# A change to a kernel

A Trainium2 kernel in Tile. Each change is traced through the code before it is run; then its result is given, and at the end why.

## The inputs

From the reference program:

~~~python
kernel_name = 'mk_gnn_preln_d2_gnn_r8_32da44'
~~~

The reference program's inputs, by name, type and shape:

~~~text
x: float32 [6250, 64]
src: int32 [200000]
dst: int32 [200000]
edge_attr_64: float32 [200000, 64]
L0_gnn_W: float32 [64, 64]
L0_gnn_b: float32 [64]
L1_gnn_msg_W1: float32 [192, 64]
L1_gnn_msg_b1: float32 [64]
L1_gnn_msg_W2: float32 [64, 64]
L1_gnn_msg_b2: float32 [64]
L1_gnn_upd_W1: float32 [128, 64]
L1_gnn_upd_b1: float32 [64]
L1_gnn_upd_W2: float32 [64, 64]
L1_gnn_upd_b2: float32 [64]
~~~

## The kernel

This version passes the check below. Parts that the changes do not touch are left out, as marked.

~~~python
from contextlib import ExitStack
import concourse.bass as bass
import concourse.tile as tile
from concourse import bass_isa, mybir
from concourse.bass import ds
from concourse.masks import make_identity
from concourse._compat import with_exitstack
F32 = mybir.dt.float32
BF16 = mybir.dt.bfloat16
F16 = mybir.dt.float16
I32 = mybir.dt.int32
I16 = mybir.dt.int16
AF = mybir.ActivationFunctionType
ALU = mybir.AluOpType
AX = mybir.AxisListType
PSUM = bass.MemoryType.PSUM
DRAM = bass.MemoryType.DRAM
DVE = mybir.EngineType.DVE
P = 128
J = 8
CE = P * J
RP, RB, RI = 125, 16, 100
G = 4
GS = 192
NS = 21
SJ = 30
SE = P * SJ
CAP = 128
RW_ = 72
# ... lines 30 to 48 left out
):
    nc = tc.nc
    N, D = x.shape
    (E,) = src.shape
    NQ = N // P
    LAST = N - NQ * P
    Q = NQ + 1
    NP = (Q + 1) * P
    C = -(-E // CE)
    TAIL = E - CE
    DONE = ((C - 1) * CE - TAIL) // J
    assert 0 < LAST < P and E > CE and ((C - 1) * CE - TAIL) % J == 0
    EB = NS * SE
    CD = -(-(E - EB) // CE)
    DDONE = (EB + (CD - 1) * CE - TAIL) // J
    assert EB < TAIL and (EB + (CD - 1) * CE - TAIL) % J == 0
    assert RP * RB * RI == E
    NB = -(-(Q * P // G) // P)
    PW = P // (2 * G)
    KA, KB = Q * G, Q * 2 * G
    EPS = 1e-5
    NG = 7
    STEPS = NG + 2
    groups = [(q, min(4, Q - q)) for q in range(0, Q, 4)]
    def reach(e):
        return e * N // E - 48
# ... lines 75 to 101 left out
    const = ctx.enter_context(tc.tile_pool(name="const", bufs=1))
    dram = ctx.enter_context(tc.tile_pool(name="dram", bufs=1, space=DRAM))
    def edges(v, c0, c1, e0=0):
        return v[e0 + c0 * CE : e0 + c1 * CE].rearrange("(c p j) -> p c j", p=P, j=J)
    def tail(v):
        return v[TAIL:E].rearrange("(p j) -> p j", j=J)
    def blocks(step, end=Q):
        return [(q, min(step, end - q)) for q in range(0, end, step)]
    def bank(psum, bufs=3):
        return psum.tile([P, 512], F32, name="bank", bufs=bufs)
    table0 = dram.tile([Q * P, D], F32, name="table0")
    table1 = dram.tile([Q * P, D], F32, name="table1")
    sorted_ = [dram.tile([CAP * Q + SE, RW_], F32, name=f"sorted{s}") for s in range(NS)]
    KS = 8
    CS = 2 * GS
    bits_d = [dram.tile([4, PW, KS, CS], BF16, name=f"bits{b}") for b in range(NB)]
    keep = tc.tile_pool(name="keep", bufs=1)
    kp = keep.__enter__()
    xs = const.tile([P, Q, D], F32, name="xs")
    x1 = xs
    dis = const.tile([P, Q], F32, name="dis")
    hT = const.tile([D + 1, NP], F32, name="hT")
    srcd = const.tile([P, CD, J], I32, name="srcd")
    sel = const.tile([P, CD, J], F32, name="sel")
    nsel = const.tile([P, CD], F32, name="nsel")
    ends = const.tile([P, 2, CD], F32, name="ends")
    at_i = const.tile([1, NS + CD], I32, name="at_i")
    more_i = const.tile([1, 1], I32, name="more_i")
    h0 = kp.tile([P, Q, D], F32, name="h0")
    key_a = kp.tile([P, NB * P], F32, name="key_a")
    key_b = kp.tile([P, NB * P // 2], F32, name="key_b")
    table = kp.tile([P, PW, P], BF16, name="table")
    hs = kp.tile([P, Q, 3, D], BF16, name="hs")
    bad_i = kp.tile([1, 1], I32, name="bad_i")
    flag = kp.tile([P, NS + 1], F32, name="flag")
    bits = kp.tile([P, NS, SJ, 2], I32, name="bits")
    hib = kp.tile([P, NS, SJ], BF16, name="hib")
    zero = kp.tile([P, 7 * RW_], F32, name="zero")
    upper_b = kp.tile([P, P], BF16, name="upper_b")
    top = kp.tile([P, P], F32, name="top")
    want = kp.tile([P, NS + CD], F32, name="want")
    more = kp.tile([P, 10], F32, name="more")
    def clear(s, b):
        if s < NS:
            nc.sync.dma_start(
                sorted_[s][: CAP * Q].rearrange("(r b h) d -> r b (h d)", b=Q // 7, h=7)[:, b],
                zero[:CAP])
    def set_dis(pool, pdeg):
        deg = pool.tile([P, Q], F32, name="deg1")
        nc.vector.tensor_scalar(deg, pdeg, 1.0, None, op0=ALU.add)
        nc.scalar.activation(deg, deg, AF.Sqrt)
        nc.vector.reciprocal(dis, deg)
    def gs_block(psum, gs, q, n):
        ph = psum.tile([P, 8, D], F32, name="ph", bufs=2)
        for i in range(n):
            nc.tensor.matmul(ph[:, i, :], hT[:D, (q + i) * P : (q + i + 1) * P], w0_sb,
                             start=True, stop=True)
        nc.vector.tensor_tensor(gs[:, q : q + n, :], ph[:, :n, :],
                                dis[:, q : q + n, None].to_broadcast([P, n, D]), ALU.mult)
    with tc.tile_pool(name="pre", bufs=1) as pre, \
         tc.tile_pool(name="pre_ps", bufs=2, space=PSUM) as psum, \
         tc.manual_schedule(engines={mybir.EngineType.PE, DVE, mybir.EngineType.Activation,
                                     mybir.EngineType.SP, mybir.EngineType.Pool}):
        def few(n):
            return psum.tile([P, 512], F32, name="few")[:, :n]
        runs = pre.tile([P, RB, RI], I32, name="runs")
        dstr = runs[:RP]
        nc.sync.dma_start(dstr, dst.rearrange("(p b i) -> p b i", b=RB, i=RI))
        dstb = pre.tile([P, NS, SJ], I32, name="dstb")
        srcb = pre.tile([P, NS, SJ], I32, name="srcb")
# ... lines 172 to 178 left out
        w0_sb = const.tile([D, D], F32, name="w0_sb")
        nc.sync.dma_start(w0_sb, w0)
        b0_sb = const.tile([P, D], F32, name="b0_sb")
        nc.sync.dma_start(b0_sb, b0[None, :].to_broadcast([P, D]))
        w1a = const.tile([D, D], F32, name="w1a")
        nc.sync.dma_start(w1a, mw1[:D])
        def with_bias(name, w, b):
            t = const.tile([D + 1, D], F32, name=name)
            nc.sync.dma_start(t[:D], w)
            nc.sync.dma_start(t[D : D + 1], b[None, :])
            return t
# ... lines 190 to 192 left out
        w1e = const.tile([P, 2 * D], F32, name="w1e")
# ... lines 194 to 196 left out
        u1 = const.tile([D, 2, D], F32, name="u1")
        nc.sync.dma_start(u1, uw1.rearrange("(h p) d -> p h d", p=D))
        ub1_sb = const.tile([D, 1], F32, name="ub1_sb")
        nc.sync.dma_start(ub1_sb, ub1[:, None])
        ident = const.tile([P, P], F32, name="ident")
        make_identity(nc, ident)
        iota = const.tile([P, P], F32, name="iota")
        nc.gpsimd.iota(iota, pattern=[[1, P]], base=0, channel_multiplier=0,
                       allow_small_or_imprecise_dtypes=True)
        ti = pre.tile([P, 4], I32, name="ti")
        nc.gpsimd.iota(ti[:, :1], pattern=[[0, 1]], base=0, channel_multiplier=1)
        num = pre.tile([P, P], I32, name="num")
        nc.gpsimd.iota(num, pattern=[[1, P]], base=0, channel_multiplier=0)
        first_i = pre.tile([P, 1], I32, name="first_i")
        nc.gpsimd.iota(first_i, pattern=[[0, 1]], base=0, channel_multiplier=G)
        gb_i = pre.tile([P, NB], I32, name="gb_i")
        nc.gpsimd.iota(gb_i, pattern=[[G * P, NB]], base=-1, channel_multiplier=G)
        iota_k = const.tile([P, KB], F16, name="iota_k")
# ... lines 215 to 217 left out
        ones_b = pre.tile([P, P], BF16, name="ones_b")
# ... lines 219 to 224 left out
        most = pre.tile([P, NS], F32, name="most")
# ... lines 226 to 229 left out
        for i in range(3):
            t = pre.tile([P, 2, KS, GS], BF16, name=f"lows{i}")
            nc.gpsimd.memset(t[:, :, KS - 1, :], 1.0)
            lows.append(t)
        eps_sb = const.tile([P, 1], F32, name="eps_sb")
        nc.vector.memset(eps_sb, EPS)
        ones = const.tile([P, P], F32, name="ones")
        nc.vector.memset(ones, 1.0)
        nc.vector.memset(more_i, 1)
        excess = pre.tile([P, NB, G + 2], F32, name="excess")
        nc.vector.memset(excess[:, :, G + 1], 0.0)
        less = pre.tile([P, G + 1], F32, name="less")
        for k in range(G + 1):
            nc.vector.memset(less[:, k : k + 1], -float(k))
        upper = pre.tile([P, P], F32, name="upper")
# ... lines 245 to 248 left out
        iota_h = const.tile([P, P], BF16, name="iota_h")
        nc.vector.tensor_copy(iota_h, iota)
        ident_h = pre.tile([P, P], F16, name="ident_h")
        nc.vector.tensor_copy(ident_h, ident)
        ident_b = const.tile([P, P], BF16, name="ident_b")
        nc.vector.tensor_copy(ident_b, ident)
        low = pre.tile([P, P], BF16, name="low")
        low_i = pre.tile([P, P], I32, name="low_i")
# ... lines 257 to 261 left out
        tf = pre.tile([P, 4], F32, name="tf")
        nc.vector.tensor_copy(tf[:, :3], ti[:, 1:4])
        quarter = pre.tile([P, 4], F32, name="quarter")
        nc.vector.tensor_scalar(quarter, iota[:, :4], tf[:, 2:3], None, op0=ALU.is_equal)
        gbase = pre.tile([P, NB], F32, name="gbase")
        nc.vector.tensor_copy(gbase, gb_i)
        odd_i = pre.tile([P, 2], I32, name="odd_i")
        nc.vector.tensor_scalar(odd_i[:, :1], first_i, G, None, op0=ALU.bitwise_and)
        nc.vector.tensor_scalar(odd_i[:, 1:], first_i, P - 1, None, op0=ALU.bitwise_and)
        odd = pre.tile([P, 2], F32, name="odd")
        nc.vector.tensor_copy(odd, odd_i)
        QB = 4 * NB
        fi = pre.tile([RP, 2, RB], I32, name="fi")
# ... lines 275 to 277 left out
        ff = pre.tile([RP, 2, RB], BF16, name="ff")
        nc.vector.tensor_copy(ff, fi)
        under = pre.tile([RP, RB, P], BF16, name="under")
        at_q = pre.tile([RP, RB, QB], BF16, name="at_q")
        over_q = pre.tile([RP, RB, QB], BF16, name="over_q")
# ... lines 283 to 292 left out
        c1 = pre.tile([P, NB, 4], F32, name="c1")
        nc.vector.tensor_tensor(c1, pc1.rearrange("p (b j) -> p b j", j=4),
                                quarter[:, None, :].to_broadcast([P, NB, 4]), ALU.mult)
        at_run = pre.tile([P, NB], F32, name="at_run")
# ... lines 297 to 299 left out
        at_run_i = pre.tile([P, NB], I32, name="at_run_i")
# ... lines 301 to 305 left out
        fewer = pre.tile([P, NB], F32, name="fewer")
        gstart = pre.tile([P, NB], I32, name="gstart")
        gsrc = pre.tile([P, NB, GS], I32, name="gsrc")
        gdst = pre.tile([P, NB, GS], I32, name="gdst")
        def begin(b0_, n):
            s = slice(b0_, b0_ + n)
            lt = pre.tile([P, 3, RI], F32, name="lt")
            nc.vector.tensor_tensor(lt[:, :n], runs[:, s],
                                    gbase[:, s, None].to_broadcast([P, n, RI]), ALU.is_le)
            nc.vector.tensor_reduce(fewer[:, s], lt[:, :n], AX.X, ALU.add)
            nc.vector.tensor_add(fewer[:, s], fewer[:, s], at_run[:, s])
            nc.vector.tensor_scalar(gstart[:, s], fewer[:, s], float(E - GS), None, op0=ALU.min)
        begins = blocks(3, NB)
        nbit = pre.tile([P, KS, P], I32, name="nbit")
# ... lines 320 to 327 left out
        own = pre.tile([P, 2, P], F32, name="own")
# ... lines 329 to 337 left out
        pair = pre.tile([P, PW], F32, name="pair")
# ... lines 339 to 342 left out
        mean = pre.tile([P, Q], F32, name="mean")
# ... lines 344 to 348 left out
        xc = pre.tile([P, Q, D], F32, name="xc")
# ... lines 350 to 359 left out
        def offsets(b0_, n):
            s = slice(b0_, b0_ + n)
            d4 = d4s[b0_] = gdst.bitcast(F32)[:, s]
            nc.vector.tensor_tensor(d4, gdst[:, s], gbase[:, s, None].to_broadcast([P, n, GS]),
                                    ALU.subtract)
            nc.vector.tensor_scalar(d4, d4, 0.0, float(G + 1), op0=ALU.max, op1=ALU.min)
        def sums(b0_, n):
            for j in range(n):
                for k in range(G + 1):
                    over = pre.tile([P, GS], BF16, name="over", bufs=2)
                    nc.scalar.activation(over, d4s[b0_][:, j], AF.Relu, bias=less[:, k : k + 1],
                                         accum_out=excess[:, b0_ + j, k : k + 1])
# ... lines 372 to 378 left out
        var = pre.tile([P, Q], F32, name="var")
        nc.vector.tensor_reduce(var, h0, AX.X, ALU.add)
        std = pre.tile([P, Q], F32, name="std")
# ... lines 382 to 384 left out
        rstd = pre.tile([P, Q], F32, name="rstd")
# ... lines 386 to 393 left out
        def feature_major(q, n):
            pt = bank(psum, 2)[:D].rearrange("d (q p) -> d q p", q=4)
            for j in range(n):
                nc.tensor.transpose(pt[:, j, :], h0[:, q + j, :], ident)
            nc.scalar.copy(hT[:D, q * P : (q + n) * P],
                           pt[:, :n, :].rearrange("d q p -> d (q p)"))
        def keys(b0_, n):
            s = slice(b0_, b0_ + n)
            d4 = d4s[b0_]
            lo16 = pre.tile([P, 2, GS], I16, name="lo16")
# ... lines 404 to 415 left out
            far = pre.tile([P, 2, GS], F16, name="far")
            nc.vector.scalar_tensor_tensor(far[:, :n], d4, -float(G + 1), d4, op0=ALU.add, op1=ALU.mult)
            hi = pre.tile([P, 2, GS], I32, name="hi")
            nc.vector.tensor_scalar(hi[:, :n], gsrc[:, s], 7, None, op0=ALU.arith_shift_right)
            ka = pre.tile([P, 2, P], F32, name="ka")
            nc.vector.scalar_tensor_tensor(ka[:, :n], hi[:, :n, :P], float(G), d4[:, :, :P],
                                           op0=ALU.mult, op1=ALU.add)
            kb = pre.tile([P, 2, GS - P], F32, name="kb")
# ... lines 424 to 426 left out
            kt = pre.tile([P, 2, 2, P], F16, name="kt", bufs=2)
# ... lines 428 to 433 left out
            for i, to in enumerate((key_a, key_b)):
                pk = psum.tile([P, 2, P], F16, name="pk")
# ... lines 436 to 457 left out
        pick = pre.tile([P, G, P], F32, name="pick")
        place = pre.tile([P, G], F32, name="place")
# ... lines 460 to 463 left out
        cnt = pre.tile([P, G, NB], F32, name="cnt")
        first = pre.tile([P, NB, G + 1], F32, name="first")
        nc.vector.tensor_sub(first, excess[:, :, : G + 1], excess[:, :, 1:])
        nc.vector.tensor_sub(cnt.rearrange("p k b -> p b k"), first[:, :, :G], first[:, :, 1:])
        spread = pre.tile([P, G, NB, 4], F32, name="spread")
# ... lines 469 to 474 left out
        miss = pre.tile([P, 1], F32, name="miss")
# ... lines 476 to 496 left out
        lead = pre.tile([P, NS], F32, name="lead")
# ... lines 498 to 500 left out
        base = pre.tile([P, NS], F32, name="base")
# ... lines 502 to 516 left out
        w2u = const.tile([D + 1, D], F32, name="w2u")
        pw = few(D + 1)[:D]
        nc.tensor.transpose(pw, w2, ident[: D + 1, : D + 1])
        w2t = pre.tile([D, D + 1], F32, name="w2t")
# ... lines 521 to 524 left out
    def node_steps(pool, psum, t, q0, n):
# ... lines 526 to 535 left out
        h = pool.tile([P, 7, D], F32, name="h1")[:, :n]
        mean = pool.tile([P, 7], F32, name="mean")[:, :n]
        nc.vector.tensor_reduce(mean, v, AX.X, ALU.add)
        nc.vector.tensor_scalar(mean, mean, 1.0 / D, None, op0=ALU.mult)
        xc = pool.tile([P, 7, D], F32, name="xc")[:, :n]
# ... lines 541 to 544 left out
        var = pool.tile([P, 7], F32, name="var")[:, :n]
        nc.vector.tensor_reduce(var, h, AX.X, ALU.add)
        yield "act"
        std = pool.tile([P, 7], F32, name="std")[:, :n]
        nc.scalar.activation(std, var, AF.Sqrt, bias=eps_sb, scale=1.0 / D)
        yield "dve"
        rstd = pool.tile([P, 7], F32, name="rstd")[:, :n]
# ... lines 552 to 568 left out
        a = pool.tile([P, 7, D], F32, name="a1")[:, :n]
        nc.scalar.copy(a, pn)
        nc.sync.dma_start(table1[q0 * P : (q0 + n) * P, :].rearrange("(q p) d -> p q d", p=P), a)
    class General:
        def __init__(self, pool):
            self.dsti = pool.tile([P, C, J], I32, name="dsti", bufs=1)
            self.srci = pool.tile([P, C, J], I32, name="srci", bufs=1)
# ... lines 576 to 579 left out
            self.dstf = pool.tile([P, C, J], F32, name="dstf", bufs=1)
            self.rel = pool.tile([P, C, J], F32, name="rel", bufs=1)
            self.at = pool.tile([P, C], F32, name="at", bufs=1)
            self.at_i = pool.tile([1, C], I32, name="at_ig", bufs=1)
            with tc.tile_pool(name="gw", bufs=1) as win:
                nc.vector.tensor_copy(self.dstf, self.dsti)
                least = win.tile([P, C], F32, name="least")
                most = win.tile([P, C], F32, name="most")
                nc.vector.tensor_reduce(least, self.dstf, AX.X, ALU.min, negate=True)
                nc.vector.tensor_reduce(most, self.dstf, AX.X, ALU.max)
                nleast = win.tile([P, C], F32, name="nleast")
                amost = win.tile([P, C], F32, name="amost")
# ... lines 592 to 594 left out
                span = win.tile([P, C], F32, name="span")
                nc.vector.tensor_add(span, amost, nleast)
                widest = win.tile([1, 1], I32, name="widest")
                nc.vector.tensor_reduce(widest, span[:1], AX.X, ALU.max)
                quot = win.tile([1, 1], I32, name="quot")
                nc.vector.tensor_scalar(quot, widest, 7, None, op0=ALU.arith_shift_right)
                passes_sb = pool.tile([1, 1], I32, name="passes_sb", bufs=1)
# ... lines 602 to 607 left out
        def windows(self):
            nc.vector.tensor_tensor(self.rel, self.dstf,
                                    self.at[:, :, None].to_broadcast([P, C, J]), ALU.subtract)
            nc.vector.tensor_scalar(self.at_i, self.at[:1], float(NP - P), 0.0, op0=ALU.min,
                                    op1=ALU.max)
        def next_windows(self):
            nc.vector.tensor_scalar(self.at, self.at, float(P), None, op0=ALU.add)
    def window_of(at_i, c):
        return nc.values_load(at_i[0:1, c : c + 1], engines=[DVE], min_val=0, max_val=NP - P,
                              skip_runtime_bounds_check_because="it is clamped to this range")
    def one_hot(pool, c, rel):
        m = pool.tile([P, J, P], F32, name="m", bufs=3)
        for j in range(J):
            nc.vector.tensor_scalar(m[:, j, :], iota, rel[:, c, j : j + 1], None, op0=ALU.is_equal)
        return m
    def gather(pool, c, srci, table, bufs=4):
        g = pool.tile([P, J, D], F32, name="g", bufs=bufs)
        for j in range(J):
            nc.gpsimd.indirect_dma_start(
                out=g[:, j, :], out_offset=None, in_=table[:, :],
                in_offset=bass.IndirectOffsetOnAxis(ap=srci[:, c, j : j + 1], axis=0))
        return g
    def section_events(pool, psum, at, pace, placed, run):
        qs = pool.tile([P, Q, SJ], BF16, name="qs", bufs=1)
        nc.vector.tensor_copy(qs, iota_h[:, :Q, None].to_broadcast([P, Q, SJ]))
        words = run.bitcast(I32)
        nc.vector.memset(words, 0x3F803F80)
        for q in range(7):
            at_ = q * (SJ + 1)
            nc.vector.memset(words[:, at_ // 2 : at_ // 2 + 1], 0x3F80 if at_ % 2 else 0x3F800000)
        run = run.bitcast(BF16)[:, : 7 * (SJ + 1)]
        shift = pool.tile([P, 7], I32, name="shift", bufs=1)
        nc.gpsimd.iota(shift, pattern=[[1, 7]], base=0, channel_multiplier=0)
        spare = pool.tile([P, SJ], F32, name="spare", bufs=1)
        nc.gpsimd.iota(spare, pattern=[[P, SJ]], base=CAP * Q, channel_multiplier=1,
                       allow_small_or_imprecise_dtypes=True)
        class Section:
            def __init__(self, s):
                self.s = s
                self.done = []
                self.edges = {}
            def mark(self):
                self.has = pool.tile([P, Q, SJ + 1], BF16, name="has", bufs=1)
                nc.vector.tensor_tensor(self.has[:, :, 1:],
                                        hib[:, self.s, None, :].to_broadcast([P, Q, SJ]), qs,
                                        ALU.is_equal)
            def before(self):
                self.pr = bank(psum)[:, :Q]
                for j in range(SJ):
                    nc.tensor.matmul(self.pr, upper_b, self.has[:, :, 1 + j], start=(j == 0),
                                     stop=(j == SJ - 1))
            def carry(self):
                nc.scalar.copy(self.has[:, :, 0], self.pr)
            def scan(self, i):
                if i == 0:
                    self.upto = pool.tile([P, Q, SJ + 1], BF16, name="upto", bufs=1)
                for q in range(28 * i, (28, Q)[i], 7):
                    upto, has = (t[:, q : q + 7].rearrange("p q j -> p (q j)")
                                 for t in (self.upto, self.has))
                    nc.vector.tensor_tensor_scan(upto, run, has, 0.0, op0=ALU.mult, op1=ALU.add)
            def own(self):
                nc.vector.tensor_mul(self.upto[:, :, 1:], self.upto[:, :, 1:], self.has[:, :, 1:])
            def add_up(self, i):
                if i == 0:
                    self.place = pool.tile([P, SJ], F32, name="place")
                h = SJ // 2
                nc.vector.tensor_reduce(
                    self.place[:, i * h : (i + 1) * h],
                    self.upto[:, :, 1 + i * h : 1 + (i + 1) * h].rearrange("p q j -> p j q"), AX.X,
                    ALU.add)
            def target(self):
                s, place = self.s, self.place
                nc.vector.tensor_reduce(flag[:, s : s + 1], place, AX.X, ALU.max)
                nc.vector.scalar_tensor_tensor(place, place, float(Q), hib[:, s], op0=ALU.mult,
                                               op1=ALU.add)
                self.to = pool.tile([P, SJ], I32, name="to", bufs=3)
                nc.vector.scalar_tensor_tensor(self.to, place, float(-Q), spare, op0=ALU.add,
                                               op1=ALU.min)
            def codes(self):
                s = self.s
                self.rows = pool.tile([P, SJ, RW_], F32, name="rows", bufs=2)
                bit = self.bit = pool.tile([P, SJ * 2, 7], I32, name="bit", bufs=1)
                nc.vector.tensor_tensor(
                    bit, bits[:, s].rearrange("p j t -> p (j t)")[:, :, None].to_broadcast([P, SJ * 2, 7]),
                    shift[:, None, :].to_broadcast([P, SJ * 2, 7]), ALU.arith_shift_right)
                nc.vector.tensor_scalar(bit, bit, 1, None, op0=ALU.bitwise_and)
            def signs(self):
                s, bit = self.s, self.bit
                nc.vector.tensor_scalar(self.rows.bitcast(BF16)[:, :, 2 * D + 2 :],
                                        bit.rearrange("p (j t) k -> p j (t k)", t=2),
                                        2.0, -1.0, op0=ALU.mult, op1=ALU.add)
                nc.vector.tensor_scalar(self.rows[:, :, D], bits[:, s, :, 1], 1.0, None, op0=ALU.add)
            def load(self, j0, n):
                own = edge_attr[self.s * SE : (self.s + 1) * SE].rearrange("(p j) d -> p j d", j=SJ)
                ea = pool.tile([P, J, D], F32, name="ea", bufs=3)
                nc.sync.dma_start(ea[:, :n], own[:, j0 : j0 + n])
                self.edges[j0] = ea
            def turn(self, j0, n):
                ea = self.edges[j0]
                self.pe = bank(psum).rearrange("p (k e) -> p k e", k=4)
                for k in range(n // 2):
                    nc.tensor.transpose(
                        self.pe[:, k, :],
                        ea[:, 2 * k : 2 * k + 2, :].rearrange("p j d -> p (j d)"), ident)
            def turned(self, j0, n):
                self.eT = pool.tile([P, 4, P], F32, name="eT")
                nc.scalar.copy(self.eT[:, : n // 2], self.pe[:, : n // 2])
            def term(self, j0, n):
                self.py = bank(psum).rearrange("p (j d) -> p j d", j=J)
                for k in range(n // 2):
                    nc.tensor.matmul(self.py[:, 2 * k : 2 * k + 2, :].rearrange("p j d -> p (j d)"),
                                     self.eT[:, k, :], w1e, start=True, stop=True)
            def put(self, j0, n):
                nc.scalar.copy(self.rows[:, j0 : j0 + n, :D], self.py[:, :n])
                for j in range(j0, j0 + n):
                    put = nc.gpsimd.indirect_dma_start(
                        out=sorted_[self.s][:, :], in_=self.rows[:, j, :], in_offset=None,
                        out_offset=bass.IndirectOffsetOnAxis(ap=self.to[:, j : j + 1], axis=0)).ins
                    for other in self.done:
                        tc.declare_no_dep(put, other, reason="their rows are distinct")
                    self.done.append(put)
                placed.extend(self.done[-n:])
# ... lines 730 to 748 left out
    with tc.If(is_bad < 1) as branch:
        with tc.tile_pool(name="cw", bufs=2) as cw, tc.tile_pool(name="cn", bufs=1) as cn, \
             tc.tile_pool(name="c_ps", bufs=2, space=PSUM) as psum:
            NW = 7
            six = cw.tile([P, 1], F32, name="six", bufs=1)
            nc.vector.memset(six, -6.0)
            small = psum.tile([P, 512], F32, name="small", bufs=1)
            QP = 4
            NQD = PW // QP
            def low_bits(n, e, ol):
                w, q = divmod(n, NQD)
                pl = bank(psum)
                nc.tensor.matmul(pl, cbs[w][:, e * P : (e + 1) * P],
                                 table[:, q * QP : (q + 1) * QP, :].rearrange("p i n -> p (i n)"),
                                 start=True, stop=True)
                nc.scalar.activation(ol[:, e].rearrange("p i n -> p (i n)"), pl, AF.Relu, bias=six)
            def count(n, i, a, ol):
                w, q = divmod(n, NQD)
                pc = psum.tile([P, 2, 512], F32, name="pc")
                for u in range(2):
                    pr = w * PW + q * QP + i + u
                    for e in range(3):
                        key, col, m, name = ((key_a, 2 * pr + e, KA, "cka") if e < 2 else
                                             (key_b, pr, KB, "ckb"))
                        ok = cw.tile([P, m], BF16, name=name, bufs=16 if e < 2 else 8)
# ... lines 774 to 779 left out
                        nc.tensor.matmul(to, ol[:, e, i + u, :], ok, start=(e == 0), stop=(e == 2),
                                         skip_group_check=True)
                c = (q * QP + i) * 2 * G
                def out_(copy):
                    copy(a[:, :, c : c + 4 * G].rearrange("p h (u t) -> p u h t", u=2),
                         pc[:, :, :KB].rearrange("p u (h t) -> p u h t", t=2 * G))
                if q == NQD - 1 and i:
                    at(n + 1, "dve", lambda: out_(nc.vector.tensor_copy))
                else:
                    out_(nc.scalar.copy)
            def apply(w, part):
                pg = small[:, w % 2 * 3 * D : (w % 2 + 1) * 3 * D]
                if part == 0:
                    nc.tensor.matmul(pg, ident_b, hs[:, w].rearrange("p k d -> p (k d)"),
                                     start=True, stop=False, skip_group_check=True)
                for h in range(part * Q // NQD, (part + 1) * Q // NQD):
                    nc.tensor.matmul(pg, as_[w][:, h, :], hs[:, h].rearrange("p k d -> p (k d)"),
                                     start=False, stop=(h == Q - 1), skip_group_check=True)
# ... lines 798 to 800 left out
            def reduce(w):
                q0, n = [g for g in node_groups if g[0] <= w][-1]
                if w == q0:
                    aggs[q0] = cn.tile([P, NW, D], F32, name="agg")
                pg = small[:, w % 2 * 3 * D : (w % 2 + 1) * 3 * D]
                nc.vector.tensor_reduce(aggs[q0][:, w - q0, :],
                                        pg.rearrange("p (k d) -> p d k", k=3), AX.X, ALU.add)
                if w == q0 + n - 1:
                    run_nodes(node_steps(cn, psum, aggs[q0][:, :n], q0, n))
            def run_nodes(steps):
                engine = next(steps, None)
                if engine is not None:
                    at(here[0] + (2 if engine == "dve" else 1), engine, lambda: run_nodes(steps))
            def chunk_events(n0):
                dstd = cn.tile([P, CD, J], I32, name="dstd")
                off = dstd.bitcast(F32)
                lead = cn.tile([P, CD], F32, name="lead")
                part = -(-CD // 4)
                pb = []
                def load():
                    nc.sync.dma_start(dstd[:, : CD - 1, :], edges(dst, 0, CD - 1, EB))
                    nc.sync.dma_start(dstd[:, CD - 1, :], tail(dst))
                def least():
                    pb.append(bank(psum)[:, :CD])
                    nc.tensor.matmul(pb[0], top, lead, start=True, stop=True)
                def base():
                    nc.vector.tensor_copy(lead, pb[0])
                    nc.vector.tensor_scalar(at_i[:, NS:], lead[:1], float(NP - P), 0.0, op0=ALU.min,
                                            op1=ALU.max)
                    nc.vector.tensor_tensor(want[:, NS:], lead, want[:, NS:], ALU.is_lt)
                def third(i):
                    s = slice(i * part, min(CD, (i + 1) * part))
                    n = s.stop - s.start
                    t = cn.tile([P, part, J], BF16, name="third")[:, :n]
                    nc.vector.tensor_tensor(t, off[:, s], off[:, s, J - 1 : J].to_broadcast([P, n, J]),
                                            ALU.not_equal)
                    nc.vector.tensor_mul(t, t, sel[:, s])
                    nc.vector.tensor_reduce(more[:, 4 + i : 5 + i], t.rearrange("p c j -> p (c j)"), AX.X,
                                            ALU.max)
                def last():
                    for i in range(2):
                        nc.vector.tensor_copy(ends[:, i], off[:, :, i * (J - 1)])
                    nc.vector.memset(ends[:DDONE, :, CD - 1], -1.0)
                    nc.vector.tensor_reduce(more[:, 8:9], want, AX.X, ALU.max)
                def all_():
                    nc.vector.tensor_scalar(more[:, :2], more[:, :2], float(P), None, op0=ALU.is_ge)
                    nc.vector.tensor_scalar(more[:, 2:4], more[:, 2:4], 0.0, None, op0=ALU.is_lt)
                    nc.vector.tensor_reduce(flag[:, NS:], more, AX.X, ALU.max)
                flat = off.rearrange("p c j -> p (c j)")
                at(n0, "sp", load)
                at(n0 + 12, "dve", lambda: nc.vector.tensor_copy(lead, dstd[:, :, 0]))
                at(n0 + 12, "pe", least)
                at(n0 + 14, "dve", base)
                for i, f in enumerate((
                        lambda: nc.vector.tensor_tensor(
                            off, dstd, lead[:, :, None].to_broadcast([P, CD, J]), ALU.subtract),
                        lambda: nc.vector.tensor_tensor(
                            sel, off, off[:, :, 0:1].to_broadcast([P, CD, J]), ALU.not_equal),
                        *[lambda i=i: third(i) for i in range(4)],
                        lambda: nc.vector.tensor_reduce(more[:, 0:1], flat, AX.X, ALU.max),
                        lambda: nc.vector.tensor_reduce(more[:, 2:3], flat, AX.X, ALU.min),
                        lambda: nc.vector.tensor_reduce(nsel, sel, AX.X, ALU.add),
                        last, all_)):
                    at(n0 + 16 + 2 * i, "dve", f)
            here, events = [0], {}
            def at(n, engine, f):
                n = int(2 * n) / 2 if engine == "dve" else int(n)
                events.setdefault((n, engine), []).append(f)
            def do(engine, half=0):
                for f in events.pop((here[0] + half, engine), []):
                    f()
            assert Q % NW == 0
            NQUADS = Q * NQD
            put, cbs, as_, ols = [], {}, {}, {}
            def load_bits(w):
                cbs[w] = cw.tile([P, CS], BF16, name="cb", bufs=3)
                nc.sync.dma_start(cbs[w], bits_d[w // 4][w % 4].rearrange("i k s -> (i k) s"))
            def new_low_bits(n):
                ols[n] = cw.tile([P, 3, QP, P], BF16, name="cl", bufs=3)
            with tc.manual_schedule(engines={mybir.EngineType.PE, DVE, mybir.EngineType.Activation,
                                             mybir.EngineType.SP}):
                section_events(cw, psum, at, (NQUADS - 8) / NS, put,
                               small[:, 6 * D : 6 * D + 7 * (SJ + 1) // 2 + 1])
# ... lines 884 to 888 left out
                while here[0] < NQUADS + 1 or events:
                    n = here[0]
                    w, q = divmod(n, NQD)
                    if q == 0 and w + 1 < Q:
                        load_bits(w + 1)
                    do("sp")
# ... lines 895 to 899 left out
                    if n < NQUADS:
                        if q == 0:
                            as_[w] = cw.tile([P, Q, P], BF16, name="a")
                        count(n, 0, as_[w], ols[n])
                    do("dve")
                    if n + 1 < NQUADS:
                        low_bits(n + 1, 2, ols[n + 1])
                    if n < NQUADS:
                        count(n, QP // 2, as_[w], ols.pop(n))
                    do("dve", 0.5)
                    if 0 < w and n <= NQUADS:
                        for part in range(NQD) if w == Q else [q]:
                            apply(w - 1, part)
                        if w == Q or q == NQD - 1:
                            at(n + 1, "dve", lambda w=w: reduce(w - 1))
                    do("pe")
                    here[0] += 1
                    assert here[0] < NQUADS + 60
            seen = cw.tile([P, J, D], F32, name="ea", bufs=3).rearrange("p j d -> p (j d)")
            fence = nc.sync.dma_start(seen[:1, :RW_], sorted_[NS - 1][:1, :]).ins
            for i in put:
                tc.add_manual_dep(
# ... lines 922 to 924 left out
            over = cn.tile([P, NS + 1], F32, name="over")
            nc.vector.tensor_scalar(over[:, :NS], flag[:, :NS], float(CAP), None, op0=ALU.is_gt)
            nc.vector.tensor_copy(over[:, NS:], flag[:, NS:])
            some = cn.tile([P, 2], F32, name="some")
# ... lines 929 to 931 left out
    with branch.Else():
        with tc.tile_pool(name="gen", bufs=1) as gen:
            all_ = General(gen)
            dsti = all_.dsti
            acc = gen.tile([D, NP], F32, name="acc0")
            nc.gpsimd.memset(acc, 0.0)
            with tc.tile_pool(name="gen_oh", bufs=3) as oh, \
                 tc.tile_pool(name="gen_ps", bufs=2, space=PSUM) as psum:
                ti = oh.tile([P, C, J], I32, name="ti", bufs=1)
                hi = oh.tile([P, C, J], F32, name="hi", bufs=1)
                lo = oh.tile([P, C, J], F32, name="lo", bufs=1)
# ... lines 943 to 946 left out
                pdeg = psum.tile([P, Q], F32, name="pdeg", bufs=1)
                for c in range(C):
                    ol = oh.tile([P, J, P], BF16, name="ol")
                    oq = oh.tile([P, J, Q], BF16, name="oq")
# ... lines 951 to 959 left out
                gs = gen.tile([P, Q, D], F32, name="gs")
# ... lines 961 to 965 left out
            with tc.tile_pool(name="e0", bufs=1) as pool, \
                 tc.tile_pool(name="e0_ps", bufs=3, space=PSUM) as psum:
                with tc.For_i(0, all_.passes, 1):
                    all_.windows()
                    for c in range(C):
# ... lines 971 to 973 left out
                        pa = psum.tile([D, P], F32, name="pa")
# ... lines 975 to 979 left out
            with tc.tile_pool(name="mid", bufs=2) as mid, \
                 tc.tile_pool(name="mid_ps", bufs=2, space=PSUM) as psum:
                for q, n in blocks(7):
                    pm = psum.tile([P, 7, D], F32, name="pm")
# ... lines 984 to 986 left out
                    sums = mid.tile([P, 7, D], F32, name="sums")[:, :n]
# ... lines 988 to 991 left out
    late = ctx.enter_context(tc.tile_pool(name="late", bufs=1))
    acc = late.tile([D + 1, NP], F32, name="acc")
    def end_groups(pool, slot):
        uts = []
        for i in range(2):
            t = pool.tile([D + 1, 4 * P], F32, name=f"ut{i}", bufs=1)
            nc.gpsimd.memset(t[D : D + 1, :], 1.0)
            uts.append(t)
        for q, n in groups:
# ... lines 1001 to 1010 left out
            o = pool.tile([P, 4, D], F32, name="o")
# ... lines 1012 to 1021 left out
    with tc.If(is_more < 1) as rows:
        with tc.tile_pool(name="r1", bufs=2) as pool, \
             tc.tile_pool(name="r1_ps", bufs=1, space=PSUM) as psum:
            NSUM = 3
            sums = []
            for i in range(NSUM):
                t = pool.tile([P, 2, D + 1], F32, name=f"sums{i}", bufs=1)
                nc.gpsimd.memset(t[:, 0, D : D + 1], float(J))
                sums.append(t)
            def slot():
                return psum.tile([P, 512], F32, name="pl", bufs=2)
            def chunk_rows(c):
                e0 = min(EB + c * CE, TAIL)
                return edge_attr[e0 : e0 + CE].rearrange("(p j) d -> p j d", j=J)
            def front(c):
                ea = pool.tile([P, J, D], F32, name="ea", bufs=3)
# ... lines 1038 to 1040 left out
                hw = pool.tile([D + 1, P], F32, name="hw")
                nc.vector.tensor_copy(hw, hT[:, ds(w, P)])
                m = pool.tile([P, 2, P], F32, name="m", bufs=3)
# ... lines 1044 to 1047 left out
                pe = psum.tile([P, J // 2, P], F32, name="pe")
# ... lines 1049 to 1052 left out
                eT = pool.tile([P, J // 2, P], F32, name="eT")
                nc.scalar.copy(eT, pe)
                mix = psum.tile([P, 512], F32, name="mix")
# ... lines 1056 to 1060 left out
                mT = pool.tile([P, 2, P], F32, name="mT")
                nc.scalar.copy(mT, pm)
                nc.tensor.matmul(pb, hw, w1b, start=True, stop=True)
                bw = pool.tile([P, D], F32, name="bw")
                nc.scalar.copy(bw, pb)
                pp = psum.tile([P, J, D], F32, name="pp")
# ... lines 1067 to 1071 left out
                z = pool.tile([P, J, D], F32, name="z")
# ... lines 1073 to 1077 left out
                h = pool.tile([P, 2, J, D], F32, name="h")
# ... lines 1079 to 1087 left out
            def back(s, m, w):
                pa = slot()[: D + 1, :P]
                for i in range(2):
                    nc.tensor.matmul(pa, s[:, i, :], m[:, i, :], start=(i == 0), stop=(i == 1))
                nc.vector.tensor_add(acc[:, ds(w, P)], acc[:, ds(w, P)], pa)
            def chunks():
                pending = None
                for c in range(CD):
                    this = front(c)
                    if pending is not None:
                        back(*pending)
                    pending = this
                    yield
                back(*pending)
                yield
            ts = pool.tile([P, Q, 3, D], BF16, name="ts", bufs=1)
            def in_terms(to, v, rest):
                nc.scalar.copy(to[0], v)
                nc.vector.tensor_sub(rest, v, to[0])
                nc.scalar.copy(to[1], rest)
                nc.vector.tensor_sub(to[2], rest, to[1])
            def split_table():
                for q, n in blocks(7):
                    v = pool.tile([P, NG, P], F32, name="ms")[:, :, :D]
                    nc.sync.dma_start(
                        v[:, :n], table1[q * P : (q + n) * P, :].rearrange("(q p) d -> p q d", p=P))
                    rest = pool.tile([P, NG, D], F32, name="zs")
                    in_terms([ts[:, q : q + n, i] for i in range(3)], v, rest)
            NT = 14 * NG
            code = pool.tile([NT, 14, P], BF16, name="code", bufs=1)
            def set_code():
                with tc.tile_pool(name="cd", bufs=1) as cd:
                    r = cd.tile([NT, 3], I32, name="r")
# ... lines 1121 to 1126 left out
                    which = cd.tile([NT, 1], F32, name="which")
                    nc.vector.tensor_copy(which, r[:, 1:2])
                    n = cd.tile([NT, P], I32, name="n")
# ... lines 1130 to 1135 left out
                    mine = cd.tile([NT, 14], F32, name="mine")
# ... lines 1137 to 1139 left out
            six = pool.tile([P, 1], F32, name="six", bufs=1)
            nc.vector.memset(six, -6.0)
            iota_1 = pool.tile([P, P], F32, name="iota_1", bufs=1)
            nc.vector.tensor_scalar(iota_1, iota, 1.0, None, op0=ALU.add)
            NH = 3
            hid = []
            for i in range(NH):
                t = pool.tile([P, NG, D + 1], F32, name=f"hid{i}", bufs=1)
                nc.gpsimd.memset(t[:, :, D : D + 1], 1.0)
                hid.append(t)
            def load(s, es, b):
                nc.sync.dma_start(
                    es[:, 7 * b : 7 * b + 7, :].rearrange("r h d -> r (h d)"),
                    sorted_[s][: CAP * Q].rearrange("(r b h) d -> r b (h d)", b=Q // 7, h=7)[:, b])
            def sections():
                after = pool.tile([CAP, Q, RW_], F32, name="es")
                for b in range(Q // 7):
                    load(0, after, b)
                for s in range(NS):
                    es = after
                    w = window_of(at_i, s)
                    hw = pool.tile([D + 1, P], F32, name="hw")
                    nc.vector.tensor_copy(hw, hT[:, ds(w, P)])
                    duo = psum.tile([P, 2048], mybir.dt.uint8, name="duo")
                    pc = duo[:NT, : 2 * NG * CAP].bitcast(BF16).rearrange("p (g e) -> p g e", g=NG)
                    pa = duo[:, 2048 - 4 * (D + 1) :].bitcast(F32)
                    cv = pool.tile([CAP, Q, 14], BF16, name="cv", bufs=1)
# ... lines 1167 to 1172 left out
                    ct = pool.tile([NT, NG, CAP], BF16, name="ct")
# ... lines 1174 to 1176 left out
                    bs = pool.tile([P, 3, D], BF16, name="bs")
                    rest = pool.tile([P, D], F32, name="br")
                    in_terms([bs[:, i] for i in range(3)], pb, rest)
                    yield
                    if s + 1 < NS:
                        after = pool.tile([CAP, Q, RW_], F32, name="es")
                    for k in range(NG):
                        if s + 1 < NS:
                            load(s + 1, after, k)
                        oh = pool.tile([P, 2, NG, CAP], BF16, name="oh")
# ... lines 1187 to 1195 left out
                        z = pool.tile([P, NG, D], F32, name="zs")
                        for g0, n in blocks(4, NG):
                            pz = psum.tile([P, 4, 2, D], F32, name="pz", bufs=2)
# ... lines 1199 to 1212 left out
                        m = pool.tile([P, NG, P], F32, name="ms")
# ... lines 1214 to 1223 left out
                    sa = pool.tile([P, D + 1], F32, name="sa")
# ... lines 1225 to 1237 left out
    with rows.Else():
        def edge_rows(c):
            e0 = min(c * CE, TAIL)
            return edge_attr[e0 : e0 + CE].rearrange("(p j) d -> p j d", j=J)
        with tc.tile_pool(name="e1", bufs=2) as pool, \
             tc.tile_pool(name="e1_ps", bufs=1, space=PSUM) as psum:
            NH = 3
            hid = []
            nc.gpsimd.memset(acc, 0.0)
            for i in range(NH):
                t = pool.tile([P, J, D + 1], F32, name=f"hid{i}", bufs=1)
# ... lines 1249 to 1251 left out
            def front(c):
                ea = pool.tile([P, J, D], F32, name="ea", bufs=4)
# ... lines 1254 to 1257 left out
                hw = pool.tile([D + 1, P], F32, name="hw")
                nc.vector.tensor_copy(hw, hT[:, ds(w, P)])
                pe = psum.tile([P, J // 2, P], F32, name="pe")
# ... lines 1261 to 1263 left out
                eT = pool.tile([P, J // 2, P], F32, name="eT")
                nc.scalar.copy(eT, pe)
                mT = pool.tile([P, J, P], F32, name="mT")
                for k in range(2):
                    pm = psum.tile([P, 4, P], F32, name="pm", bufs=2)
# ... lines 1269 to 1274 left out
                pb = psum.tile([P, D], F32, name="pb")
                nc.tensor.matmul(pb, hw, w1b, start=True, stop=True)
                bw = pool.tile([P, D], F32, name="bw")
                nc.scalar.copy(bw, pb)
                pp = psum.tile([P, J, D], F32, name="pp", bufs=2)
# ... lines 1280 to 1286 left out
                z = pool.tile([P, J, D], F32, name="z")
# ... lines 1288 to 1291 left out
            def back(h, m, w):
                pa = psum.tile([D + 1, P], F32, name="pa", bufs=2)
                for j in range(J):
                    nc.tensor.matmul(pa, h[:, j, :], m[:, j, :], start=(j == 0), stop=(j == J - 1))
                nc.vector.tensor_add(acc[:, ds(w, P)], acc[:, ds(w, P)], pa)
# ... lines 1297 to 1305 left out
        with tc.tile_pool(name="end", bufs=2) as pool, \
             tc.tile_pool(name="end_ps", bufs=4, space=PSUM) as psum:
            for _ in end_groups(pool, lambda: psum.tile([P, 512], F32, name="pl")):
                pass
_INS = ['x', 'src', 'dst', 'edge_attr_64', 'L0_gnn_W', 'L0_gnn_b', 'L1_gnn_msg_W1', 'L1_gnn_msg_b1',
        'L1_gnn_msg_W2', 'L1_gnn_msg_b2', 'L1_gnn_upd_W1', 'L1_gnn_upd_b1', 'L1_gnn_upd_W2',
        'L1_gnn_upd_b2']
_OUTS = [((6250, 64), 'float32')]
def kernel(**inputs):
# ... lines 1315 to 1321 left out
    for name in _INS:
        a = _np.ascontiguousarray(inputs[name])
        arrays[f"in_{name}_dram"] = a
        args.append(nc.dram_tensor(f"in_{name}_dram", a.shape, _mybir.dt.from_np(a.dtype), kind="ExternalInput").ap())
    for i, (shape, dtype) in enumerate(_OUTS):
        dt = _mybir.dt.from_np(_np.dtype(dtype))
        args.append(nc.dram_tensor(f"out_{i}_dram", shape, dt, kind="ExternalOutput").ap())
# ... lines 1329 to 1334 left out
~~~

## The check

Each version is built for the chip and then run in the instruction-level simulator with its race detector on. The run must end, and the outputs must be finite and agree with the reference within bounds. A version can fail by a data race, a semaphore race, a deadlock, NaN or inf, wrong values, a read of memory that it has not written, or a refusal by the build. The simulator fills memory that was never written with NaN and refuses most reads of bytes that still belong to an earlier tile. Tile gives a tile its slot at its first write; tiles of one tag take their slots in the order in which the code first writes them, while other ready work may be reordered; a deadlock over slots is found when the kernel is built.

## Change 1, to the kernel above

~~~diff
--- before.py
+++ after.py
@@ -627,7 +627,7 @@
                 out=g[:, j, :], out_offset=None, in_=table[:, :],
                 in_offset=bass.IndirectOffsetOnAxis(ap=srci[:, c, j : j + 1], axis=0))
         return g
-    def section_events(pool, psum, at, pace, placed, run):
+    def section_events(pool, psum, at, pace, placed, run, scans, sums):
         qs = pool.tile([P, Q, SJ], BF16, name="qs", bufs=1)
         nc.vector.tensor_copy(qs, iota_h[:, :Q, None].to_broadcast([P, Q, SJ]))
         words = run.bitcast(I32)
@@ -664,7 +664,11 @@
                 for q in range(28 * i, (28, Q)[i], 7):
                     upto, has = (t[:, q : q + 7].rearrange("p q j -> p (q j)")
                                  for t in (self.upto, self.has))
-                    nc.vector.tensor_tensor_scan(upto, run, has, 0.0, op0=ALU.mult, op1=ALU.add)
+                    scan = nc.vector.tensor_tensor_scan(upto, run, has, 0.0, op0=ALU.mult,
+                                                        op1=ALU.add).ins
+                    for other in sums[-80:]:
+                        tc.declare_no_dep(scan, other, reason="the flags lie behind the sums")
+                    scans.append(scan)
             def own(self):
                 nc.vector.tensor_mul(self.upto[:, :, 1:], self.upto[:, :, 1:], self.has[:, :, 1:])
             def add_up(self, i):
@@ -787,14 +791,18 @@
                     at(n + 1, "dve", lambda: out_(nc.vector.tensor_copy))
                 else:
                     out_(nc.scalar.copy)
+            def summed(product):
+                for scan in scans[-21:]:
+                    tc.declare_no_dep(product.ins, scan, reason="the flags lie behind the sums")
+                sums_of.append(product.ins)
             def apply(w, part):
                 pg = small[:, w % 2 * 3 * D : (w % 2 + 1) * 3 * D]
                 if part == 0:
-                    nc.tensor.matmul(pg, ident_b, hs[:, w].rearrange("p k d -> p (k d)"),
-                                     start=True, stop=False, skip_group_check=True)
+                    summed(nc.tensor.matmul(pg, ident_b, hs[:, w].rearrange("p k d -> p (k d)"),
+                                            start=True, stop=False, skip_group_check=True))
                 for h in range(part * Q // NQD, (part + 1) * Q // NQD):
-                    nc.tensor.matmul(pg, as_[w][:, h, :], hs[:, h].rearrange("p k d -> p (k d)"),
-                                     start=False, stop=(h == Q - 1), skip_group_check=True)
+                    summed(nc.tensor.matmul(pg, as_[w][:, h, :], hs[:, h].rearrange("p k d -> p (k d)"),
+                                            start=False, stop=(h == Q - 1), skip_group_check=True))
             node_groups = blocks(NW, 42) + [(42, 4), (46, 3)]
             assert sum(node_groups[-1]) == Q
             aggs = {}
@@ -872,6 +880,7 @@
             assert Q % NW == 0
             NQUADS = Q * NQD
             put, cbs, as_, ols = [], {}, {}, {}
+            scans, sums_of = [], []
             def load_bits(w):
                 cbs[w] = cw.tile([P, CS], BF16, name="cb", bufs=3)
                 nc.sync.dma_start(cbs[w], bits_d[w // 4][w % 4].rearrange("i k s -> (i k) s"))
@@ -880,7 +889,7 @@
             with tc.manual_schedule(engines={mybir.EngineType.PE, DVE, mybir.EngineType.Activation,
                                              mybir.EngineType.SP}):
                 section_events(cw, psum, at, (NQUADS - 8) / NS, put,
-                               small[:, 6 * D : 6 * D + 7 * (SJ + 1) // 2 + 1])
+                               small[:, 6 * D : 6 * D + 7 * (SJ + 1) // 2 + 1], scans, sums_of)
                 chunk_events(24)
                 load_bits(0)
                 new_low_bits(0)
~~~

### Trace

1. The diff, hunk by hunk.
- Hunk 1: `section_events` takes two more Python lists, `scans` and `sums`.
- Hunk 2: each `tensor_tensor_scan` (VectorE; reads `run` in PSUM tile `small` and `has` in SBUF, writes `upto`) is declared independent of the last 80 entries of `sums`, then appended to `scans`.
- Hunk 3: new helper `summed`. Each matmul of `apply` (TensorE, writes `pg` in `small`) is declared independent of the last 21 scans, then appended to `sums_of`. The operands and the `start`/`stop` flags are unchanged.
- Hunk 4: `scans, sums_of = [], []`.
- Hunk 5: the call passes the two lists; the slice for `run` is unchanged.
No tile, tag, shape or instruction is added. Only dependency edges between the scans and the `apply` matmuls go away.

2. Constants. The output is `(6250, 64)`, so N = 6250 and D = 64. NQ = 48, LAST = 106, Q = 49. PW = 128 // 8 = 16, QP = 4, NQD = 4, NQUADS = 196. The pace passed to `section_events` is (196 − 8) / 21 ≈ 8.95 steps per section.

3. Where the bytes lie. `small = psum.tile([P, 512], F32, name="small", bufs=1)` is 512 × 4 = 2048 bytes per partition, exactly one bank, on all 128 partitions.
- `pg = small[:, w % 2 * 3 * D : (w % 2 + 1) * 3 * D]`: columns 0..191 (bytes 0..767) for even w, columns 192..383 (bytes 768..1535) for odd w.
- `run = small[:, 6 * D : 6 * D + 7 * (SJ + 1) // 2 + 1]`: 7 × 31 = 217, 217 // 2 + 1 = 109, so columns 384..492 (bytes 1536..1971).
- The scan reads `run.bitcast(BF16)[:, :217]`, bytes 1536..1969.
The byte ranges of `pg` and `run` are disjoint, so the stated reason holds address by address. Both ranges sit in the same bank, and both accesses cover all four quadrants.

4. Do the new names build? `sums` is a parameter of `section_events`, captured by `Section.scan`; it hides the earlier `def sums` and is the list `sums_of`. `summed` reads `scans` and `sums_of` as closure names; they are assigned at `scans, sums_of = [], []`, before the `while` loop that first calls `apply`. `.ins` is taken from a builder's return value, as in `put`. `sums[-80:]` on an empty list loops zero times. Names resolve at first use.

5. Who writes `run` before the first scan? `nc.vector.memset(words, 0x3F803F80)` and the seven one-word memsets, I32 writes into PSUM by VectorE. These are not in `scans`, so their edges to the scans and to the first matmul into `small` stay. The scan has one PSUM tensor input (`run`) and one SBUF input (`has`), within the one-PSUM-input limit for VectorE. A `start=True` matmul on `pg` clears written-bits over the bank and leaves the data of `run` alone, so the values read are unchanged by order alone.

6. How many instructions the windows cover.
- `scan(0)`: `range(0, 28, 7)` gives 4 scans; `scan(1)`: `range(28, 49, 7)` gives 3. That is 7 per section, so `scans[-21:]` is the last three sections, about 27 steps.
- `apply(w - 1, part)` at step n: part 0 has the identity matmul plus h = 0..11 (13 matmuls); parts 1 and 2 have h = 12..23 and 24..35 (12 each); part 3 has h = 36..48 (13). That is 50 per w. `sums[-80:]` reaches back about six and a half steps.
Every scan therefore loses its edge to the matmuls traced in the same and the preceding steps, and every matmul loses its edge to all recently traced scans.

7. Do scans and `apply` matmuls share a stretch of the loop? The lines that place the section events (730 to 748) are left out. The printed lines give 21 sections spread at a pace of 8.95 over 196 steps, while `if 0 < w and n <= NQUADS:` runs `apply` at every step from n = 4 to n = 196. For n = 0..3 there is no `apply`. From n = 4 on, any scan emitted by `do("dve")` or `do("dve", 0.5)` at step n is followed in the same step by `apply(w - 1, q)`. A middle section near n = 100 (w = 25, q = 0) meets the 13 matmuls of `apply(24, 0)` into columns 0..191; the last section meets those of w near 46 to 48.

8. Is the scan at step n still ordered before the `apply` matmuls of step n by another edge? Those matmuls read `ident_b`, `hs` and `as_[w - 1]`. `hs` and `ident_b` come from the prologue. `as_[w - 1]` is written by `out_(nc.scalar.copy)`, except its last part, written by a VectorE copy at `at(n + 1, "dve", ...)`, once per w. A second VectorE edge is `reduce`, which reads `small` once per w, at the step with q = 0. For q = 1, 2, 3 neither occurs. The remaining route is `count(n, QP // 2, ...)`, whose matmuls read `ok`; the writer of `ok` (lines 774 to 779) is left out. Even if VectorE writes `ok`, that orders only a scan issued in `do("dve")` before the later TensorE work. A scan issued in `do("dve", 0.5)` comes after those writes and has nothing between it and `apply`.

9. The other direction: is a scan at step n ordered after the `apply` matmuls of step n − 1? The scan waits for `has[:, :, 0]` from `carry` (ScalarE), which waits for the `before` matmuls, emitted through `do("pe")` at the end of some step b. The Trainium skill page "PSUM — Partial Sum Buffer" states that matmuls complete in program order, so that chain covers `apply` matmuls up to step b. `carry` falls in a later step than `before`, and there are two scan events per section. A scan two or more steps after `before`, or at a half step, has `apply` matmuls traced around it that this chain does not reach. The writes of `ok` wait on slots 16 and 8 deep, that is on `count` matmuls more than a step old. With the direct edge declared away, a VectorE read of the bank and a TensorE write of the bank stay unordered.

10. Is that a fault when the bytes differ? The same Trainium skill page states that two engines on one bank and quadrant collide whether they touch the same bytes or disjoint columns, that the hardware does not arbitrate, and that PSUM is to be guarded by bank and quadrant, not by address. The removed edges were exactly that guard: with disjoint bytes, the only dependency between a scan and an `apply` matmul was the shared bank. The declared reason answers the address question and not the bank question.

11. Remaining places. `reduce` against the matmuls keeps its edges in both directions, so `aggs` still reads finished sums. Removing edges adds no wait, so no new cycle forms; slot counts and space are unchanged. The `Else` branch and later phases are untouched.

12. Weighing. Build, space, written-before-read and values by address all close (steps 4, 5, 11). The open fault is a TensorE write of `pg` unordered with a VectorE scan read of `run` in the one bank of `small`, repeated over the sections whose scans fall after n = 4; an indirect chain would have to cover all 147 scans in both directions, and steps 8 and 9 find no such chain in the printed lines. The exact placement of the scans is unseen, which leaves some room for a pass. The forecast is a PSUM bank conflict reported as a data race, at the first section whose scans fall after n = 4.

Verdict before the run: it fails with a data race (chance of passing: 14 in 100).

### Result

The version failed with a data race.

~~~text
PsumBankConflict: PSUM bank conflict (core 0): PE WRITE(small_1169) and the earlier DVE READ(small_1169) both use PSUM bank 0, partitions 0-31, and nothing orders them: the earlier instruction is DVE instruction #438 and engine PE is only synchronized with DVE instructions through #422.
Prior Instruction I-2152 : DVE TensorScalarPtr out=[dt.bfloat16@upto_2148_set+651:[[1519, 128], [1, 217]]] in=[dt.bfloat16@small_1169_set+768:[[1024, 128], [1, 217]], 0, dt.bfloat16@has_1900_set+651:[[1519, 128], [1, 217]]] op0=AluOpType.mult reverse0=False op1=AluOpType.add reverse1=False apply_transpose=False is_tensor_scalar_addr=False is_scalar_tensor_tensor=True is_tensor_tensor_scan=True negate_second_output=False  update:S[DVE_49]++1
Current Instruction I-2086 :  PE Matmult out=[dt.float32@small_1169_set+192:[[512, 128], [1, 192]]] in=[dt.bfloat16@hs_112_set+4608:[[9408, 128], [1, 192]], dt.bfloat16@a_1554_set+3072:[[6272, 128], [1, 128]]] start_tensor_calc=False stop_tensor_calc=False tile_size=(128, 128) tile_position=(0, 0) ldweights=False 
~~~

## Trying a fix

Steps 8 to 10 found it: DVE I-2152 (#438) scans flags at BF16 offset 768 of `small`; PE I-2086, `h` = 24 of part 2, writes from column 192, synchronized only through #422. Flags need memory outside that bank; SBUF serves, since `small`, `bank` and `pc` fill all eight banks.

~~~diff
--- before.py
+++ after.py
@@ -775,5 +775,5 @@
                         key, col, m, name = ((key_a, 2 * pr + e, KA, "cka") if e < 2 else
                                              (key_b, pr, KB, "ckb"))
-                        ok = cw.tile([P, m], BF16, name=name, bufs=16 if e < 2 else 8)
+                        ok = cw.tile([P, m], BF16, name=name, bufs=16 if e < 2 else 7)
                         nc.vector.tensor_scalar(ok, iota_k[:, :m], key[:, col : col + 1], None,
                                                 op0=ALU.is_equal)
@@ -889,6 +889,6 @@
             with tc.manual_schedule(engines={mybir.EngineType.PE, DVE, mybir.EngineType.Activation,
                                              mybir.EngineType.SP}):
-                section_events(cw, psum, at, (NQUADS - 8) / NS, put,
-                               small[:, 6 * D : 6 * D + 7 * (SJ + 1) // 2 + 1], scans, sums_of)
+                run = cw.tile([P, 7 * (SJ + 1) // 2 + 1], F32, name="run", bufs=1)
+                section_events(cw, psum, at, (NQUADS - 8) / NS, put, run, scans, sums_of)
                 chunk_events(24)
                 load_bits(0)
~~~

The scans then read and write only SBUF, so no scan and `apply` matmul share a bank and the declarations remove no needed edge. The 436-byte tile is paid for by one 784-byte `ckb` slot, so SBUF should not grow; seven slots should suffice because each one-hot goes to the next matmul. Left-out uses of `small`, or a build complaint about declarations between instructions that no longer share a tile, remain small risks. Chance of passing: 85 in 100.

The patched version passed the check.

The run confirms the cure: the scans' flags lie in SBUF, outside the bank that `apply` writes, and scans and sums still need not wait on each other; the patched version was not run on a chip. It gives up one `ckb` slot, which no run tested alone. "each one-hot goes to the next matmul" rests in part on lines 776 to 779, which are left out. The declarations are now redundant, and their reason text is stale.

## Why change 1 failed

The rule comes from the Trainium skill page "PSUM — Partial Sum Buffer": two engines that access one bank and quadrant at the same time collide even on disjoint columns. Before the change, Tile's ordering of accesses to `small` protected these scans and matmuls.

By that page, an overlap on a chip raises `PSUM_COLLISION` with status 1004 and mostly corrupts the scan's read (not run).

The trace in hindsight. Step 10 decided it, on the layout of step 3. The reported pair likely belongs to step 9's direction, a scan traced after the matmul but run before it. The result settles step 12's doubt: no indirect chain orders every scan. Left-out lines or guesses carried step 7's placing of scans ("w near 46 to 48"), step 8's "`hs` ... from the prologue" and writer of `ok` (the patch's context lines show that VectorE writes it), and step 9's placing of `before` and `carry`. The message does not name the section, so step 12's "first section" stays unconfirmed. The patched version makes the declared independence true by moving the flags.

To carry over. Before accepting a `declare_no_dep` between instructions of two engines that touch one PSUM tile, compute the bank and quadrants of both operands. Disjoint columns in the same bank and quadrant still need the two accesses ordered, by that edge or by a chain of other waits.
